# A change to a kernel

A Trainium2 kernel in Tile for eight cores. Each change is traced through the code before it is run; then its result is given, and at the end why.

## The inputs

From the reference program:

~~~python
kernel_name = 'mk_seq_preln_d1_jaxref_r8_f2696e'
_drawn_inputs = setup_float32
def setup_float32(seed: int=0):
    np.random.seed(seed)
    _w = jnp.asarray
    def _L0_attn_setup():
        import jax, jax.numpy as jnp
        import numpy as np
        NUM_HEADS = 16
        HIDDEN = 128
        HEAD = HIDDEN // NUM_HEADS
        key = jax.random.key(0)
        k1, k2 = jax.random.split(key)
        embeddings = jax.random.normal(k1, (4, 256, HIDDEN), dtype=jnp.float32)
        w_qkv = jax.random.normal(k2, (HIDDEN, 3 * HIDDEN), dtype=jnp.float32) * (1.0 / np.sqrt(HIDDEN))
        return {'embeddings': embeddings, 'w_qkv': w_qkv}
    _L0_attn_in = _L0_attn_setup()
    def _L0_ffn_setup():
        import jax, jax.numpy as jnp
        import numpy as np
        EPS = 1e-09
        key = jax.random.key(0)
        k1, k2, k3, k4 = jax.random.split(key, 4)
        B, T, H, D, E = (2, 256, 128, 128, 8)
        x = jax.random.normal(k1, (B, T, H), dtype=jnp.float32)
        gate_w = jax.random.normal(k2, (E, H), dtype=jnp.float32) * 0.02
        gate_up_proj = jax.random.normal(k3, (E, H, 2 * D), dtype=jnp.float32) * 0.02
        down_proj = jax.random.normal(k4, (E, D, H), dtype=jnp.float32) * 0.02
        return {'x': x, 'gate_w': gate_w, 'gate_up_proj': gate_up_proj, 'down_proj': down_proj}
    _L0_ffn_in = _L0_ffn_setup()
    _d = {'L0_attn_embeddings': _L0_attn_in['embeddings'], 'L0_attn_w_qkv': _L0_attn_in['w_qkv'], 'L0_ffn_gate_w': _L0_ffn_in['gate_w'], 'L0_ffn_gate_up_proj': _L0_ffn_in['gate_up_proj'], 'L0_ffn_down_proj': _L0_ffn_in['down_proj']}
    _x0 = _d['L0_attn_embeddings']
    _d['L0_attn_embeddings'] = jax.random.normal(jax.random.fold_in(jax.random.key(0), 1), (16, 512, 128), dtype=_x0.dtype)
    del _x0
    return _d
def setup_float32(seed=0):
    import zlib
    import numpy as np
    out = dict(_drawn_inputs(seed))
    spreads = {}
    factors = {'L0_ffn_gate_w': 8.0, 'L0_ffn_gate_up_proj': 8.0, 'L0_ffn_down_proj': 8.0}
    for name, (base, spread) in spreads.items():
        noise = np.random.default_rng([zlib.crc32(name.encode()), seed]).standard_normal(out[name].shape)
        drawn = base * np.exp(spread * noise) if base else spread * noise
        out[name] = jnp.asarray(drawn.astype(out[name].dtype))
    for name, factor in factors.items():
        out[name] = (out[name] * factor).astype(out[name].dtype)
    return out
def setup_inputs():
    return {k: jnp.asarray(v).astype(jnp.bfloat16) for k, v in setup_float32(0).items()}
~~~

## The kernel

This version passes the check below.

~~~python
import math
import concourse.bass as bass
from concourse import mybir
from concourse.masks import make_identity
F32 = mybir.dt.float32
BF16 = mybir.dt.bfloat16
ACT = mybir.ActivationFunctionType
ALU = mybir.AluOpType
AX = mybir.AxisListType
ENG = mybir.EngineType
NCORE = 8
H = 16
D = 8
HID = 128
NE = 8
SCALE = 1.0 / math.sqrt(128.0)
GROUPS = [list(range(8))]
F2MAX = 40.0
EPS = 1e-9
BLOCKS = [(0, 0, 2), (0, 2, 2), (1, 0, 2), (1, 2, 1), (1, 3, 1)]
def input_shard_spec():
    return {"L0_attn_embeddings": (("core_a", "core_b", "hbm"), None, None)}
def kernel(tc, ins, outs):
    nc = tc.nc
    x_d = ins["L0_attn_embeddings"]
    w_d = ins["L0_attn_w_qkv"]
    gw_d = ins["L0_ffn_gate_w"]
    gu_d = ins["L0_ffn_gate_up_proj"]
    dp_d = ins["L0_ffn_down_proj"]
    out_d = outs[0]
    PSUM = bass.MemoryType.PSUM
    DRAM = bass.MemoryType.DRAM
    with (
        tc.tile_pool(name="const", bufs=1) as cp,
        tc.tile_pool(name="work", bufs=2) as wp,
        tc.tile_pool(name="pt", bufs=5) as pp,
        tc.tile_pool(name="dr", bufs=2, space=DRAM) as drp,
        tc.tile_pool(name="ps_s", bufs=2, space=PSUM) as ps_s,
        tc.tile_pool(name="ps_f", bufs=2, space=PSUM) as ps_f,
        tc.tile_pool(name="ps_o", bufs=1, space=PSUM) as ps_o,
        tc.tile_pool(name="ps_m", bufs=1, space=PSUM) as ps_m,
    ):
        x_sb = cp.tile([128, 2, 4, HID], BF16, name="x_sb")
        xr = x_d.rearrange("b (p t) h -> p b t h", t=4)
        nc.sync.dma_start(out=x_sb[:, 0], in_=xr[:, 0])
        w_sb = cp.tile([128, 384], BF16, name="w_sb")
        nc.scalar.dma_start(out=w_sb[:], in_=w_d[:, :])
        nc.sync.dma_start(out=x_sb[:, 1], in_=xr[:, 1])
        gw_sb = cp.tile([NE, HID], BF16, name="gw_sb")
        nc.sync.dma_start(out=gw_sb[:], in_=gw_d[:, :])
        gu_sb = cp.tile([128, NE, 256], BF16, name="gu_sb")
        nc.sync.dma_start(out=gu_sb[:], in_=gu_d.rearrange("e h q -> h e q"))
        dp_sb = cp.tile([128, NE, HID], BF16, name="dp_sb")
        nc.sync.dma_start(out=dp_sb[:], in_=dp_d.rearrange("e q h -> q e h"))
        warm = cp.tile([128, 512], BF16, name="warm")
        epsb = cp.tile([128, 1], F32, name="epsb")
        epsq = cp.tile([128, 1], F32, name="epsq")
        thr = cp.tile([1, 1], F32, name="thr")
        nhalf = cp.tile([128, 8], F32, name="nhalf")
        vaug = cp.tile([128, 2, 4, H, 9], BF16, name="vaug")
        vsafe = cp.tile([128, 2, 4, H, 9], BF16, name="vsafe")
        idb = cp.tile([128, 128], BF16, name="idb")
        idf = cp.tile([128, 128], F32, name="idf")
        mask = cp.tile([128, H], F32, name="mask")
        bd = cp.tile([128, H, D], F32, name="bd")
        xres = cp.tile([128, 2, 4, HID], F32, name="xres")
        nc.vector.memset(warm[:], 0.0)
        nc.vector.memset(epsb[:], 1e-5)
        nc.vector.memset(thr[:], -F2MAX)
        nc.vector.memset(nhalf[:], -0.5)
        nc.vector.memset(vaug[:, :, :, :, 8:9], 1.0)
        def head_select(t, pat):
            nc.gpsimd.memset(t, 1.0)
            nc.gpsimd.affine_select(
                out=t, in_=t, compare_op=ALU.is_ge, fill=0.0, base=0,
                pattern=[[-8, H]] + pat, channel_multiplier=1,
            )
            nc.gpsimd.affine_select(
                out=t, in_=t, compare_op=ALU.is_ge, fill=0.0, base=7,
                pattern=[[8, H]] + pat, channel_multiplier=-1,
            )
        head_select(mask[:], [])
        head_select(bd[:], [[0, D]])
        make_identity(nc, idb[:])
        nc.gpsimd.tensor_copy(xres[:, 0], x_sb[:, 0])
        nc.gpsimd.tensor_copy(xres[:, 1], x_sb[:, 1])
        kT = [cp.tile([128, 512], BF16, name=f"kT{b}") for b in range(2)]
        qT = [cp.tile([128, 512], BF16, name=f"qT{b}") for b in range(2)]
        qm = [[cp.tile([128, 512], BF16, name=f"qm{b}_{h}") for h in range(H)] for b in range(2)]
        xnT = [cp.tile([128, 512], BF16, name=f"xnT{b}") for b in range(2)]
        gwT = cp.tile([128, NE], F32, name="gwT")
        def warm_pe(n):
            for _ in range(n):
                wps = ps_s.tile([128, 512], F32, name="wps", tag="s")
                nc.tensor.matmul(wps[:], warm[:, 0:128], warm[:], start=True, stop=True)
        def guard_gram():
            gp = ps_f.tile([128, 2, 128], F32, name="gp", tag="f")
            for i in range(2):
                wi = w_sb[:, i * 128 : (i + 1) * 128]
                nc.tensor.matmul(gp[:, i], wi, wi, start=True, stop=True)
            g0 = wp.tile([128, 128], F32, name="g0")
            nc.scalar.copy(g0[:], gp[:, 0])
            return gp, g0
        def guard_norms(gp, g0):
            g1 = wp.tile([128, 128], F32, name="g1")
            nc.vector.tensor_tensor(out=g1[:], in0=g0[:], in1=gp[:, 1], op=ALU.mult)
            g2 = wp.tile([128, 128], F32, name="g2")
            gr = wp.tile([128, 1], F32, name="gr")
            nc.vector.scalar_tensor_tensor(
                out=g2[:], in0=g1[:], scalar=1.0, in1=bd[:].rearrange("p h d -> p (h d)"),
                op0=ALU.mult, op1=ALU.mult, accum_out=gr[:],
            )
            fp = ps_f.tile([1, H], F32, name="fp", tag="f")
            nc.tensor.matmul(fp[:], gr[:], mask[:], start=True, stop=True)
            return fp
        def guard_flag(fp):
            scr = wp.tile([1, H], F32, name="scr")
            flag = wp.tile([1, 1], F32, name="flag")
            nc.scalar.activation(scr[:], fp[:], ACT.Relu, bias=thr[:], accum_out=flag[:])
            return flag
        def safe_attention():
            sp = wp
            xnTs = cp.tile([128, 2, 512], BF16, name="xnTs")
            kTs = cp.tile([128, 2, 512], BF16, name="kTs")
            qTs = cp.tile([128, 2, 512], BF16, name="qTs")
            att = cp.tile([128, 2, 4, HID], F32, name="att")
            nc.gpsimd.memset(vsafe[:], 1.0)
            for b in range(2):
                for t in range(4):
                    xt = x_sb[:, b, t, :]
                    junk = sp.tile([128, HID], F32, name="junk")
                    xc = sp.tile([128, HID], F32, name="xc")
                    nm = sp.tile([128, 1], F32, name="nm")
                    var = sp.tile([128, 1], F32, name="var")
                    xn = sp.tile([128, HID], BF16, name="xns")
                    nc.scalar.activation(junk[:], xt, ACT.Copy, scale=-1.0 / HID, accum_out=nm[:])
                    nc.scalar.activation(xc[:], xt, ACT.Identity, bias=nm[:])
                    nc.scalar.activation(
                        junk[:], xc[:], ACT.Square, scale=1.0 / math.sqrt(HID), accum_out=var[:]
                    )
                    nc.gpsimd.tensor_scalar(var[:], var[:], 1e-5, None, op0=ALU.add)
                    nc.gpsimd.tensor_tensor(out=var[:], in0=var[:], in1=nhalf[:, 0:1], op=ALU.pow)
                    nc.gpsimd.tensor_scalar(xn[:], xc[:], var[:, 0:1], None, op0=ALU.mult)
                    tp = ps_m.tile([128, 128], BF16, name="tps", tag="m")
                    nc.tensor.transpose(tp[:], xn[:], idb[:])
                    nc.scalar.copy(xnTs[:, b, t * 128 : (t + 1) * 128], tp[:])
                for dst, c0 in ((qTs, 0), (kTs, 128)):
                    pr = ps_f.tile([128, 512], F32, name="prs", tag="f")
                    nc.tensor.matmul(
                        pr[:], w_sb[:, c0 : c0 + 128], xnTs[:, b, :], start=True, stop=True
                    )
                    nc.scalar.copy(dst[:, b, :], pr[:])
                vp = ps_f.tile([128, 4, H, D], F32, name="vps", tag="f")
                for t in range(4):
                    nc.tensor.matmul(
                        vp[:, t], xnTs[:, b, t * 128 : (t + 1) * 128], w_sb[:, 256:384],
                        start=True, stop=True,
                    )
                nc.scalar.copy(vsafe[:, b, :, :, 0:8], vp[:])
            with tc.For_i(0, H, 1) as h:
                for b in range(2):
                    qh = sp.tile([128, 512], BF16, name="qhs")
                    mh = sp.tile([128, 1], F32, name="mhs")
                    vh = sp.tile([128, 4, 9], BF16, name="vhs")
                    oh = sp.tile([128, 4, D], F32, name="ohs")
                    nc.gpsimd.tensor_copy(mh[:], mask[:, bass.ds(h, 1)])
                    nc.gpsimd.tensor_copy(vh[:], vsafe[:, b, :, bass.ds(h, 1), :])
                    nc.gpsimd.tensor_scalar(qh[:], qTs[:, b, :], mh[:, 0:1], None, op0=ALU.mult)
                    for t in range(4):
                        s_ps = ps_f.tile([128, 512], F32, name="sps", tag="f")
                        nc.tensor.matmul(
                            s_ps[:], qh[:, t * 128 : (t + 1) * 128], kTs[:, b, :],
                            start=True, stop=True,
                        )
                        sc = sp.tile([128, 512], F32, name="scs")
                        nc.scalar.mul(sc[:], s_ps[:], SCALE)
                        ng = sp.tile([128, 1], F32, name="ngs")
                        nc.vector.tensor_reduce(out=ng[:], in_=sc[:], op=ALU.max, axis=AX.X)
                        nc.vector.tensor_scalar(ng[:], ng[:], -1.0, None, op0=ALU.mult)
                        p = sp.tile([128, 512], BF16, name="pss")
                        nc.scalar.activation(p[:], sc[:], ACT.Exp, bias=ng[:])
                        tp = ps_m.tile([128, 512], BF16, name="tps", tag="m")
                        for kc in range(4):
                            ks = slice(kc * 128, (kc + 1) * 128)
                            nc.tensor.transpose(tp[:, ks], p[:, ks], idb[:])
                        pT = sp.tile([128, 512], BF16, name="pTs")
                        nc.scalar.copy(pT[:], tp[:])
                        op = ps_o.tile([128, 9], F32, name="ops", tag="o")
                        for kc in range(4):
                            nc.tensor.matmul(
                                op[:], pT[:, kc * 128 : (kc + 1) * 128], vh[:, kc, :],
                                start=(kc == 0), stop=(kc == 3),
                            )
                        dr = sp.tile([128, 1], F32, name="drs")
                        nc.vector.reciprocal(dr[:], op[:, 8:9])
                        nc.vector.tensor_scalar(
                            oh[:, t, :], op[:, 0:8], dr[:, 0:1], None, op0=ALU.mult
                        )
                    nc.gpsimd.tensor_copy(
                        att[:, b].rearrange("p t (h d) -> p t h d", d=D)[:, :, bass.ds(h, 1), :],
                        oh[:].unsqueeze(2),
                    )
            nc.gpsimd.tensor_tensor(out=xres[:], in0=xres[:], in1=att[:], op=ALU.add)
            nc.gpsimd.memset(w_sb[:], 0.0)
        def ln_stats(src, nt):
            st = wp.tile([128, nt, 6], F32, name=f"st{nt}")
            mv = wp.tile([128, nt, 2], F32, name=f"mv{nt}")
            for t in range(nt):
                nc.vector.bn_stats(st[:, t, :], src[:, t, :])
            for t in range(nt):
                nc.vector.bn_aggr(mv[:, t, :], st[:, t, :])
            return mv
        def ln_rstd_pool(mv, nt):
            rs = wp.tile([128, nt], F32, name=f"rs{nt}")
            nc.gpsimd.tensor_scalar(rs[:], mv[:, :, 1], 1e-5, None, op0=ALU.add)
            nc.gpsimd.tensor_tensor(out=rs[:], in0=rs[:], in1=nhalf[:, :nt], op=ALU.pow)
            return rs
        def ln_rstd_act(mv, nt):
            rs = wp.tile([128, nt], F32, name=f"rs{nt}")
            nc.scalar.activation(rs[:], mv[:, :, 1], ACT.Sqrt, bias=epsb[:])
            nc.vector.reciprocal(rs[:], rs[:])
            return rs
        def ln_apply(xn, src, mv, rs, t, eng):
            eng.tensor_scalar(
                xn, src, mv[:, t, 0:1], rs[:, t : t + 1], op0=ALU.subtract, op1=ALU.mult
            )
        class StageA:
            def __init__(self, b):
                self.b = b
            def stats(self):
                self.mv = ln_stats(x_sb[:, self.b], 4)
            def rstd(self):
                self.rs = (ln_rstd_act if self.b == 0 else ln_rstd_pool)(self.mv, 4)
            def apply(self):
                self.xn = wp.tile([128, 4, HID], BF16, name="xn")
                for t in (0, 2, 1, 3) if self.b == 0 else range(4):
                    ln_apply(
                        self.xn[:, t, :], x_sb[:, self.b, t, :], self.mv, self.rs, t,
                        nc.gpsimd if self.b == 0 and t >= 2 else nc.vector,
                    )
            def trans(self):
                tp = ps_m.tile([128, 512], BF16, name="tp", tag="m")
                for t in range(4):
                    nc.tensor.transpose(tp[:, t * 128 : (t + 1) * 128], self.xn[:, t, :], idb[:])
                self.tp = tp
            def trans_copy(self):
                nc.vector.tensor_copy(xnT[self.b][:], self.tp[:])
            def qk(self):
                b = self.b
                self.qp = ps_m.tile([128, 512], F32, name="qp", tag="m")
                nc.tensor.matmul(self.qp[:], w_sb[:, 0:128], xnT[b][:], start=True, stop=True)
                self.kp = ps_f.tile([128, 512], F32, name="kp", tag="f")
                nc.tensor.matmul(self.kp[:], w_sb[:, 128:256], xnT[b][:], start=True, stop=True)
            def q_copy(self, sl):
                nc.vector.tensor_copy(qT[self.b][:, sl], self.qp[:, sl])
            def k_copy(self, copy, sl):
                copy(kT[self.b][:, sl], self.kp[:, sl])
            def v(self):
                self.vp = ps_f.tile([128, 4, H, D], F32, name="vp", tag="f")
                for t in range(4):
                    nc.tensor.matmul(
                        self.vp[:, t], xnT[self.b][:, t * 128 : (t + 1) * 128], w_sb[:, 256:384],
                        start=True, stop=True,
                    )
            def v_copy(self):
                nc.vector.tensor_copy(vaug[:, self.b, :, :, 0:8], self.vp[:])
        LO, HI, ALL = slice(0, 256), slice(256, 512), slice(0, 512)
        def make_mask(b, h, eng, sl):
            eng.tensor_scalar(
                qm[b][h][:, sl], qT[b][:, sl], mask[:, h : h + 1], 1.0, op0=ALU.mult, op1=ALU.mult
            )
        def attn_slot(blk, i, o_ps):
            b, t0, nt = BLOCKS[blk]
            q0, nq = t0 * 128, nt * 128
            nh = 2 // nt
            heads = [i * nh + j for j in range(nh)]
            s_ps = ps_s.tile([128, nh, 4, nq], F32, name=f"s_ps{nt}", tag="s")
            for j, h in enumerate(heads):
                for kc in range(4):
                    nc.tensor.matmul(
                        s_ps[:, j, kc], kT[b][:, kc * 128 : (kc + 1) * 128],
                        qm[b][h][:, q0 : q0 + nq], start=True, stop=True,
                    )
            p = pp.tile([128, nh, 4, nq], BF16, name=f"p{nt}", tag="p")
            nc.scalar.activation(p[:], s_ps[:], ACT.Exp, scale=SCALE)
            def pv():
                for j, h in enumerate(heads):
                    for qt in range(nt):
                        for kc in range(4):
                            nc.tensor.matmul(
                                o_ps[:, qt, h, :], p[:, j, kc, qt * 128 : (qt + 1) * 128],
                                vaug[:, b, kc, h, :],
                                start=(h == 0 and qt == 0 and kc == 0), stop=(kc == 3),
                                skip_group_check=True,
                            )
            return pv
        class Post:
            def __init__(self, blk, o_ps, last):
                self.b, self.t0, self.nt = BLOCKS[blk]
                self.o_ps, self.last = o_ps, last
                self.tok = self.nt * 128
                self.ne = 2 // self.nt
                self.gu, self.gs, self.gm, self.tbs = {}, {}, {}, {}
            def norm(self):
                nt, o_ps = self.nt, self.o_ps
                rec = wp.tile([128, nt, H], F32, name=f"rec{nt}")
                nc.vector.reciprocal(rec[:], o_ps[:, :, :, 8])
                ctx = wp.tile([128, nt, H, D], F32, name=f"ctx{nt}")
                nc.vector.tensor_tensor(
                    out=ctx[:], in0=o_ps[:, :, :, 0:8],
                    in1=rec[:].unsqueeze(3).to_broadcast([128, nt, H, D]), op=ALU.mult,
                )
                self.x1 = wp.tile([128, nt, HID], F32, name=f"x1{nt}", bufs=3)
                nc.vector.tensor_tensor(
                    out=self.x1[:], in0=ctx[:].rearrange("p t h d -> p t (h d)"),
                    in1=xres[:, self.b, self.t0 : self.t0 + nt, :], op=ALU.add,
                )
                self.mv = ln_stats(self.x1, nt)
                self.rs = ln_rstd_pool(self.mv, nt)
            def ln2(self):
                nt = self.nt
                self.h2 = h2 = wp.tile([128, nt, HID], F32, name=f"h2{nt}")
                for t in range(nt):
                    ln_apply(h2[:, t, :], self.x1[:, t, :], self.mv, self.rs, t, nc.vector)
            def ln2_t(self, ts):
                nt, h2 = self.nt, self.h2
                if 0 in ts:
                    self.hp = ps_m.tile([128, nt * 128], F32, name=f"hp{nt}", tag="m")
                hp = self.hp
                for t in ts:
                    nc.tensor.transpose(hp[:, t * 128 : (t + 1) * 128], h2[:, t, :], idf[:])
                if nt - 1 in ts:
                    self.h2T32 = wp.tile([128, nt * 128], F32, name=f"h2T32{nt}")
                    nc.vector.tensor_copy(self.h2T32[:], hp[:])
                    self.h2T = wp.tile([128, nt * 128], BF16, name=f"h2T{nt}")
                    nc.vector.tensor_copy(self.h2T[:], self.h2T32[:])
            def logits(self, ts):
                nt = self.nt
                bc = [128, nt, NE]
                if 0 in ts:
                    self.lg = ps_m.tile([128, nt, NE], F32, name=f"lg{nt}", tag="m")
                lg = self.lg
                for t in ts:
                    nc.tensor.matmul(
                        lg[:, t, :], self.h2T32[:, t * 128 : (t + 1) * 128], gwT[:],
                        start=True, stop=True,
                    )
                if nt - 1 not in ts:
                    return
                mx = wp.tile([128, nt], F32, name=f"mx{nt}")
                nc.vector.tensor_reduce(out=mx[:], in_=lg[:], op=ALU.max, axis=AX.X)
                self.sh = wp.tile(bc, F32, name=f"sh{nt}")
                nc.vector.tensor_tensor(
                    out=self.sh[:], in0=lg[:], in1=mx[:].unsqueeze(2).to_broadcast(bc),
                    op=ALU.subtract,
                )
            def rexp(self):
                self.pe = wp.tile([128, self.nt, NE], F32, name=f"pe{self.nt}")
                nc.scalar.activation(self.pe[:], self.sh[:], ACT.Exp)
            def route(self):
                nt, pe = self.nt, self.pe
                bc = [128, nt, NE]
                top = wp.tile([128, nt, 8], F32, name=f"top{nt}")
                for t in range(nt):
                    nc.vector.max(out=top[:, t, :], in_=pe[:, t, :])
                sm = wp.tile([128, nt], F32, name=f"sm{nt}")
                nc.vector.tensor_reduce(out=sm[:], in_=pe[:], op=ALU.add, axis=AX.X)
                e2 = wp.tile([128, nt], F32, name=f"e2{nt}")
                nc.vector.tensor_tensor(
                    out=e2[:], in0=top[:, :, 0], in1=top[:, :, 1], op=ALU.add
                )
                nc.vector.memset(top[:, :, 2:8], -1.0)
                nc.vector.scalar_tensor_tensor(
                    out=sm[:], in0=sm[:], scalar=EPS, in1=e2[:], op0=ALU.mult, op1=ALU.add
                )
                rem = wp.tile(bc, F32, name=f"rem{nt}")
                for t in range(nt):
                    nc.vector.match_replace(
                        out=rem[:, t, :], in_to_replace=top[:, t, :],
                        in_values=pe[:, t, :], imm_value=0.0,
                    )
                nc.vector.scalar_tensor_tensor(
                    out=sm[:], in0=sm[:], scalar=EPS, in1=e2[:], op0=ALU.mult, op1=ALU.add
                )
                sel = wp.tile(bc, F32, name=f"sel{nt}")
                nc.vector.tensor_tensor(out=sel[:], in0=pe[:], in1=rem[:], op=ALU.subtract)
                nc.vector.reciprocal(sm[:], sm[:])
                self.r = wp.tile([128, NE, nt], BF16, name=f"r{nt}")
                nc.vector.scalar_tensor_tensor(
                    out=self.r[:].rearrange("p e t -> p t e"), in0=sel[:], scalar=0.5,
                    in1=sm[:].unsqueeze(2).to_broadcast(bc),
                    op0=ALU.mult, op1=ALU.mult,
                )
                self.c = wp.tile([128, NE, self.tok], BF16, name=f"c{nt}")
            def rbc_dma(self):
                nt = self.nt
                rt = ps_m.tile([NE * nt, 128], BF16, name=f"rt{nt}", tag="m")
                nc.tensor.transpose(rt[:], self.r[:].rearrange("p e t -> p (e t)"), idb[:])
                rts = wp.tile([NE * nt, 128], BF16, name=f"rts{nt}")
                nc.vector.tensor_copy(rts[:], rt[:])
                rd = drp.tile([NE * nt, 128], BF16, name=f"rd{nt}")
                nc.sync.dma_start(out=rd[:], in_=rts[:])
                self.rb = wp.tile([128, NE, self.tok], BF16, name=f"rb{nt}")
                nc.sync.dma_start(
                    out=self.rb[:].rearrange("p e q -> p (e q)"),
                    in_=rd[:].rearrange("a q -> (a q)").unsqueeze(0).to_broadcast([128, NE * self.tok]),
                )
            def rbc_pe(self):
                nt = self.nt
                per = 4 // nt
                self.rb = wp.tile([128, NE, self.tok], BF16, name=f"rb{nt}")
                for i in range(NE // per):
                    es = slice(i * per, (i + 1) * per)
                    rb = ps_f.tile([128, per, self.tok], F32, name=f"rbp{nt}", tag="f")
                    for e in range(per):
                        for t in range(nt):
                            nc.tensor.matmul(
                                rb[:, e, t * 128 : (t + 1) * 128],
                                self.r[:, i * per + e, t : t + 1].to_broadcast([128, 128]), idb[:],
                                start=True, stop=True,
                            )
                    nc.scalar.copy(self.rb[:, es, :], rb[:])
            def gu_mm(self, i, w, gu=None):
                ne, tok = self.ne, self.tok
                if w == 0:
                    if gu is None:
                        gu = ps_f.tile([128, 2, ne, tok], F32, name=f"gu{self.nt}", tag="f")[:]
                    self.gu[i] = gu
                for j in range(ne):
                    nc.tensor.matmul(
                        self.gu[i][:, w, j], gu_sb[:, i * ne + j, w * 128 : (w + 1) * 128],
                        self.h2T[:], start=True, stop=True,
                    )
            def glu_mul(self, i):
                ne, tok, gu = self.ne, self.tok, self.gu[i]
                if i % 2 == 0:
                    self.gs[i // 2] = wp.tile([128, 2, ne, tok], BF16, name="gs", tag="gs", bufs=4)
                    self.gm[i // 2] = wp.tile([128, 2, ne, tok], BF16, name="gm", tag="gm", bufs=4)
                gs, gm = self.gs[i // 2][:, i % 2], self.gm[i // 2][:, i % 2]
                nc.vector.tensor_copy(gs, gu[:, 0])
                nc.vector.tensor_tensor(out=gm, in0=gs, in1=gu[:, 1], op=ALU.mult)
            def glu(self, j):
                ne, tok = self.ne, self.tok
                th = wp.tile([128, 2, ne, tok], BF16, name="th", tag="th", bufs=3)
                nc.scalar.activation(th[:], self.gs[j][:], ACT.Tanh, scale=0.5)
                self.tbs[j] = wp.tile([128, 2, ne, tok], BF16, name="tb", tag="tb", bufs=6)
                nc.vector.scalar_tensor_tensor(
                    out=self.tbs[j][:], in0=th[:], scalar=1.0, in1=self.gm[j][:],
                    op0=ALU.add, op1=ALU.mult,
                )
            def wide(self, j):
                ne, tok = 2 * self.ne, self.tok
                gu = ps_s.tile([128, 2, ne, tok], F32, name=f"guw{self.nt}", tag="s")
                for w in range(2):
                    for e in range(ne):
                        nc.tensor.matmul(
                            gu[:, w, e], gu_sb[:, j * ne + e, w * 128 : (w + 1) * 128],
                            self.h2T[:], start=True, stop=True,
                        )
                th = wp.tile([128, ne, tok], BF16, name="thw", tag="thw", bufs=2)
                nc.scalar.activation(th[:], gu[:, 0], ACT.Tanh, scale=0.5)
                ub = wp.tile([128, ne, tok], BF16, name="ubw", tag="ubw", bufs=2)
                nc.scalar.copy(ub[:], gu[:, 1])
                ta = wp.tile([128, ne, tok], BF16, name="taw", tag="taw", bufs=2)
                nc.vector.scalar_tensor_tensor(
                    out=ta[:], in0=th[:], scalar=1.0, in1=gu[:, 0], op0=ALU.add, op1=ALU.mult
                )
                tb = wp.tile([128, 2, self.ne, tok], BF16, name="tb", tag="tb", bufs=6)
                self.tbs[j] = tb
                nc.vector.tensor_tensor(
                    out=tb[:].rearrange("p a e q -> p (a e) q"), in0=ta[:], in1=ub[:], op=ALU.mult
                )
            def scale(self, i, eng):
                n = 2 * self.ne
                sl = slice(i * n, (i + 1) * n)
                eng.tensor_tensor(
                    out=self.c[:, sl, :], in0=self.tbs[i][:].rearrange("p a e q -> p (a e) q"),
                    in1=self.rb[:, sl, :], op=ALU.mult,
                )
            def down(self):
                for t in range(self.nt):
                    self.down_mm(t, 0, NE)
                self.emit()
            def down_part(self, i0, i1):
                for i in range(i0, min(i1, self.nt * NE)):
                    self.down_mm(i // NE, i % NE, i % NE + 1)
            def down_mm(self, t, e0, e1):
                nt = self.nt
                if t == 0 and e0 == 0:
                    pool, tag = (ps_o, "o") if self.last else (ps_m, "m")
                    self.dn = pool.tile([128, nt, HID], F32, name=f"dn{nt}", tag=tag)
                for e in range(e0, e1):
                    nc.tensor.matmul(
                        self.dn[:, t, :], self.c[:, e, t * 128 : (t + 1) * 128], dp_sb[:, e, :],
                        start=(e == 0), stop=(e == NE - 1),
                    )
            def emit(self):
                nt, dn = self.nt, self.dn
                ob = wp.tile([128, nt * HID], BF16, name=f"ob{nt}")
                nc.vector.tensor_tensor(
                    out=ob[:], in0=self.x1[:].rearrange("p t h -> p (t h)"),
                    in1=dn[:].rearrange("p t h -> p (t h)"), op=ALU.add,
                )
                every = wp.tile([128, NCORE, nt * HID], BF16, name=f"every{nt}")
                with tc.collective(replica_groups=GROUPS, shared_outs=[every[:]], sems=1) as cc:
                    (recv,) = cc.sems
                    inc = cc.remote_dma_broadcast_einops(
                        every[:], ob[:], remote_sem=recv, repeat="R p f -> S p R f"
                    )
                    cc.wait_inc(recv, inc, acquire=[every[:]])
                ov = out_d.rearrange("(r b) (p t) h -> b p r t h", b=2, t=4)
                nc.sync.dma_start(
                    out=ov[self.b, :, :, self.t0 : self.t0 + nt, :],
                    in_=every[:].rearrange("p r (t h) -> p r t h", h=HID),
                )
        a0, a1 = StageA(0), StageA(1)
        with tc.manual_schedule():
            nc.scalar.activation(epsq[:], epsb[:], ACT.Sqrt)
            warm_pe(5)
            gp, g0 = guard_gram()
            warm_pe(3)
            a0.stats()
            fp = guard_norms(gp, g0)
            a0.rstd()
            flag = guard_flag(fp)
            warm_pe(1)
            a0.apply()
            a0.trans()
        unsafe = nc.values_load(
            flag[:].bitcast(mybir.dt.int32), engines=(ENG.PE, ENG.Activation, ENG.DVE, ENG.Pool, ENG.SP)
        )
        with tc.If(unsafe > 0):
            safe_attention()
        slots = [(blk, i) for blk in range(len(BLOCKS)) for i in range(8 * BLOCKS[blk][2])]
        pending = []
        sched = {}
        hold = set()
        late = []
        LATE = max(i for i, blk in enumerate(BLOCKS[:-1]) if blk[2] == 2)
        def at(s, f, pri=1):
            sched.setdefault(s, []).append((pri, f))
        def run_at(s):
            for _, f in sorted(sched.pop(s, []), key=lambda e: e[0]):
                f()
        def gw():
            gwp = ps_m.tile([128, NE], BF16, name="gwp", tag="m")
            nc.tensor.transpose(gwp[:], gw_sb[:], idb[0:NE, 0:NE])
            nc.vector.tensor_copy(gwT[:], gwp[:])
        with tc.manual_schedule():
            warm_pe(2)
            a0.trans_copy()
            a0.qk()
            warm_pe(2)
            a0.k_copy(nc.scalar.copy, LO)
            a0.k_copy(nc.scalar.copy, HI)
            a0.q_copy(LO)
            make_mask(0, 0, nc.vector, LO)
            make_mask(0, 1, nc.vector, LO)
            make_identity(nc, idf[:])
            at(0, lambda: (a0.v(), a0.q_copy(HI), make_mask(0, 2, nc.vector, LO), make_mask(0, 3, nc.vector, LO), a0.v_copy()))
            for h in range(4, H):
                at(h - 3, lambda h=h: make_mask(0, h, nc.vector, LO))
            at(1, a1.stats)
            at(2, a1.rstd)
            at(4, a1.apply)
            at(5, a1.trans)
            at(6, a1.trans_copy)
            at(7, a1.qk)
            at(8, lambda: a1.q_copy(ALL))
            at(9, lambda: a1.k_copy(nc.vector.tensor_copy, ALL))
            at(10, a1.v)
            at(11, a1.v_copy)
            at(12, gw)
            for h in range(H):
                at(3 + h // 2, lambda h=h: make_mask(0, h, nc.gpsimd, HI))
                at(11 + h, lambda h=h: make_mask(1, h, nc.gpsimd, ALL))
            for s, (blk, i) in enumerate(slots):
                nt = BLOCKS[blk][2]
                if i == 0:
                    o_ps = ps_o.tile([128, nt, H, 9], F32, name=f"o_ps{nt}", tag="o")
                pv = attn_slot(blk, i, o_ps)
                pending.append(pv)
                n = 0 if s in hold else 1 if len(pending) < 4 else 2
                while n and len(pending) > 2:
                    pending.pop(0)()
                    n -= 1
                run_at(s)
                if i == 8 * nt - 1 and blk < len(BLOCKS) - 1:
                    P = Post(blk, o_ps, blk >= LATE)
                    hold.update({s + 3, s + 4})
                    at(s + 2, P.norm, 0)
                    if nt == 1:
                        at(s + 5, P.ln2, 0)
                        at(s + 8, lambda P=P: P.ln2_t([0]), 2)
                        at(s + 9, lambda P=P: P.logits([0]), 0)
                        late.append(P)
                        continue
                    at(s + 5, P.ln2, 0)
                    at(s + 7, lambda P=P: P.ln2_t(list(range(P.nt))), 0)
                    for t in range(nt):
                        at(s + 9 + t, lambda P=P, t=t: P.logits([t]), 0)
                    at(s + 10, P.rexp)
                    at(s + 13, P.route, 2)
                    nu = 4 * nt
                    for g in range(nu):
                        k = s + 9 + ((7 * g) // 4 if blk < LATE else g)
                        at(k, lambda P=P, g=g: (P.gu_mm(g, 0), P.gu_mm(g, 1), P.glu_mul(g)))
                        if g % 2:
                            at(k + 2, lambda P=P, g=g: P.glu(g // 2))
                    if blk >= LATE:
                        at(s + 16, P.rbc_dma)
                        late.append(P)
                    else:
                        at(s + 16, P.rbc_dma)
                        for g in range(nu // 2):
                            at(s + 22 + g, lambda P=P, g=g: P.scale(g, nc.gpsimd))
                        for j in range(4):
                            at(s + 28 + j, lambda P=P, j=j: P.down_part(4 * j, 4 * j + 4))
                        at(s + 32, P.emit)
            for k in sorted(sched):
                run_at(k)
            for pv in pending:
                pv()
        P = Post(len(BLOCKS) - 1, o_ps, True)
        P.norm()
        P.ln2()
        P.ln2_t(list(range(P.nt)))
        P.logits(list(range(P.nt)))
        P.rexp()
        for j in range(2 * P.nt):
            P.wide(j)
        P.route()
        P.rbc_pe()
        for Q in late[::-1]:
            if Q.nt == 1:
                Q.rexp()
                for j in range(2):
                    Q.wide(j)
                Q.route()
                Q.rbc_pe()
            for j in range(2 * Q.nt):
                Q.scale(j, nc.vector)
            Q.down()
        for j in range(2 * P.nt):
            P.scale(j, nc.vector)
        P.down()
~~~

## The check

Each version is built for the chip and then run in the instruction-level simulator with its race detector on. The run must end, and the outputs must be finite and agree with the reference within bounds. A version can fail by a data race, a semaphore race, a deadlock, NaN or inf, wrong values, a read of memory that it has not written, or a refusal by the build. The simulator fills memory that was never written with NaN and refuses most reads of bytes that still belong to an earlier tile. Tile gives a tile its slot at its first write; tiles of one tag take their slots in the order in which the code first writes them, while other ready work may be reordered; a deadlock over slots is found when the kernel is built.

## Change 1, to the kernel above

~~~diff
--- before.py
+++ after.py
@@ -300,7 +300,7 @@
                 self.o_ps, self.last = o_ps, last
                 self.tok = self.nt * 128
                 self.ne = 2 // self.nt
-                self.gu, self.gs, self.gm, self.tbs = {}, {}, {}, {}
+                self.gu, self.gs, self.gm, self.tbs, self.th, self.ub = {}, {}, {}, {}, {}, {}
             def norm(self):
                 nt, o_ps = self.nt, self.o_ps
                 rec = wp.tile([128, nt, H], F32, name=f"rec{nt}")
@@ -322,7 +322,7 @@
                 self.h2 = h2 = wp.tile([128, nt, HID], F32, name=f"h2{nt}")
                 for t in range(nt):
                     ln_apply(h2[:, t, :], self.x1[:, t, :], self.mv, self.rs, t, nc.vector)
-            def ln2_t(self, ts):
+            def ln2_t(self, ts, act=False):
                 nt, h2 = self.nt, self.h2
                 if 0 in ts:
                     self.hp = ps_m.tile([128, nt * 128], F32, name=f"hp{nt}", tag="m")
@@ -330,10 +330,13 @@
                 for t in ts:
                     nc.tensor.transpose(hp[:, t * 128 : (t + 1) * 128], h2[:, t, :], idf[:])
                 if nt - 1 in ts:
+                    self.h2T = wp.tile([128, nt * 128], BF16, name=f"h2T{nt}")
+                    if act:
+                        nc.scalar.copy(self.h2T[:], hp[:])
                     self.h2T32 = wp.tile([128, nt * 128], F32, name=f"h2T32{nt}")
                     nc.vector.tensor_copy(self.h2T32[:], hp[:])
-                    self.h2T = wp.tile([128, nt * 128], BF16, name=f"h2T{nt}")
-                    nc.vector.tensor_copy(self.h2T[:], self.h2T32[:])
+                    if not act:
+                        nc.vector.tensor_copy(self.h2T[:], self.h2T32[:])
             def logits(self, ts):
                 nt = self.nt
                 bc = [128, nt, NE]
@@ -405,11 +408,12 @@
                     out=self.rb[:].rearrange("p e q -> p (e q)"),
                     in_=rd[:].rearrange("a q -> (a q)").unsqueeze(0).to_broadcast([128, NE * self.tok]),
                 )
-            def rbc_pe(self):
+            def rbc_pe(self, lo=0, hi=99):
                 nt = self.nt
                 per = 4 // nt
-                self.rb = wp.tile([128, NE, self.tok], BF16, name=f"rb{nt}")
-                for i in range(NE // per):
+                if lo == 0:
+                    self.rb = wp.tile([128, NE, self.tok], BF16, name=f"rb{nt}")
+                for i in range(lo, min(hi, NE // per)):
                     es = slice(i * per, (i + 1) * per)
                     rb = ps_f.tile([128, per, self.tok], F32, name=f"rbp{nt}", tag="f")
                     for e in range(per):
@@ -449,18 +453,26 @@
                     op0=ALU.add, op1=ALU.mult,
                 )
             def wide(self, j):
+                self.wide_mm(j)
+                self.wide_act(j)
+                self.wide_dve(j)
+            def wide_mm(self, j):
                 ne, tok = 2 * self.ne, self.tok
-                gu = ps_s.tile([128, 2, ne, tok], F32, name=f"guw{self.nt}", tag="s")
+                self.gu[j] = gu = ps_s.tile([128, 2, ne, tok], F32, name=f"guw{self.nt}", tag="s")
                 for w in range(2):
                     for e in range(ne):
                         nc.tensor.matmul(
                             gu[:, w, e], gu_sb[:, j * ne + e, w * 128 : (w + 1) * 128],
                             self.h2T[:], start=True, stop=True,
                         )
-                th = wp.tile([128, ne, tok], BF16, name="thw", tag="thw", bufs=2)
+            def wide_act(self, j):
+                ne, tok, gu = 2 * self.ne, self.tok, self.gu[j]
+                self.th[j] = th = wp.tile([128, ne, tok], BF16, name="thw", tag="thw", bufs=4)
                 nc.scalar.activation(th[:], gu[:, 0], ACT.Tanh, scale=0.5)
-                ub = wp.tile([128, ne, tok], BF16, name="ubw", tag="ubw", bufs=2)
+                self.ub[j] = ub = wp.tile([128, ne, tok], BF16, name="ubw", tag="ubw", bufs=4)
                 nc.scalar.copy(ub[:], gu[:, 1])
+            def wide_dve(self, j):
+                ne, tok, gu, th, ub = 2 * self.ne, self.tok, self.gu[j], self.th[j], self.ub[j]
                 ta = wp.tile([128, ne, tok], BF16, name="taw", tag="taw", bufs=2)
                 nc.vector.scalar_tensor_tensor(
                     out=ta[:], in0=th[:], scalar=1.0, in1=gu[:, 0], op0=ALU.add, op1=ALU.mult
@@ -478,22 +490,20 @@
                     in1=self.rb[:, sl, :], op=ALU.mult,
                 )
             def down(self):
-                for t in range(self.nt):
-                    self.down_mm(t, 0, NE)
+                self.down_part(0, NE)
                 self.emit()
-            def down_part(self, i0, i1):
-                for i in range(i0, min(i1, self.nt * NE)):
-                    self.down_mm(i // NE, i % NE, i % NE + 1)
-            def down_mm(self, t, e0, e1):
+            def down_part(self, e0, e1):
                 nt = self.nt
-                if t == 0 and e0 == 0:
+                if e0 == 0:
                     pool, tag = (ps_o, "o") if self.last else (ps_m, "m")
                     self.dn = pool.tile([128, nt, HID], F32, name=f"dn{nt}", tag=tag)
                 for e in range(e0, e1):
-                    nc.tensor.matmul(
-                        self.dn[:, t, :], self.c[:, e, t * 128 : (t + 1) * 128], dp_sb[:, e, :],
-                        start=(e == 0), stop=(e == NE - 1),
-                    )
+                    for t in range(nt):
+                        nc.tensor.matmul(
+                            self.dn[:, t, :], self.c[:, e, t * 128 : (t + 1) * 128],
+                            dp_sb[:, e, :], start=(e == 0 and t == 0), stop=(e == NE - 1),
+                            skip_group_check=True,
+                        )
             def emit(self):
                 nt, dn = self.nt, self.dn
                 ob = wp.tile([128, nt * HID], BF16, name=f"ob{nt}")
@@ -591,8 +601,8 @@
                     at(s + 2, P.norm, 0)
                     if nt == 1:
                         at(s + 5, P.ln2, 0)
-                        at(s + 8, lambda P=P: P.ln2_t([0]), 2)
-                        at(s + 9, lambda P=P: P.logits([0]), 0)
+                        at(s + 7, lambda P=P: P.ln2_t([0]), 2)
+                        at(s + 8, lambda P=P: P.logits([0]), 0)
                         late.append(P)
                         continue
                     at(s + 5, P.ln2, 0)
@@ -608,39 +618,50 @@
                         if g % 2:
                             at(k + 2, lambda P=P, g=g: P.glu(g // 2))
                     if blk >= LATE:
-                        at(s + 16, P.rbc_dma)
                         late.append(P)
                     else:
                         at(s + 16, P.rbc_dma)
                         for g in range(nu // 2):
                             at(s + 22 + g, lambda P=P, g=g: P.scale(g, nc.gpsimd))
                         for j in range(4):
-                            at(s + 28 + j, lambda P=P, j=j: P.down_part(4 * j, 4 * j + 4))
-                        at(s + 32, P.emit)
+                            at(s + 26 + j, lambda P=P, j=j: P.down_part(2 * j, 2 * j + 2))
+                        at(s + 30, P.emit)
+            L, M = late
+            P = Post(len(BLOCKS) - 1, o_ps, True)
+            for pv in pending:
+                pv()
+            P.norm()
             for k in sorted(sched):
                 run_at(k)
-            for pv in pending:
-                pv()
-        P = Post(len(BLOCKS) - 1, o_ps, True)
-        P.norm()
-        P.ln2()
-        P.ln2_t(list(range(P.nt)))
-        P.logits(list(range(P.nt)))
-        P.rexp()
-        for j in range(2 * P.nt):
-            P.wide(j)
-        P.route()
-        P.rbc_pe()
-        for Q in late[::-1]:
-            if Q.nt == 1:
-                Q.rexp()
-                for j in range(2):
-                    Q.wide(j)
-                Q.route()
-                Q.rbc_pe()
-            for j in range(2 * Q.nt):
-                Q.scale(j, nc.vector)
-            Q.down()
-        for j in range(2 * P.nt):
-            P.scale(j, nc.vector)
-        P.down()
+            M.rexp()
+            M.wide_mm(0)
+            M.wide_mm(1)
+            M.wide_act(0)
+            M.route()
+            L.rbc_pe(0, 2)
+            P.ln2()
+            P.ln2_t([0], act=True)
+            M.wide_dve(0)
+            P.logits([0])
+            M.wide_act(1)
+            P.rexp()
+            P.wide_mm(0)
+            P.wide_act(0)
+            M.wide_dve(1)
+            P.wide_mm(1)
+            P.wide_act(1)
+            P.wide_dve(0)
+            P.route()
+            M.rbc_pe()
+            P.wide_dve(1)
+            M.scale(0, nc.vector)
+            M.scale(1, nc.vector)
+            M.down()
+            P.rbc_pe()
+            P.scale(0, nc.vector)
+            P.scale(1, nc.vector)
+            P.down()
+            L.rbc_pe(2, 4)
+            for j in range(4):
+                L.scale(j, nc.gpsimd)
+            L.down()
~~~

### Trace

1. Hunks in order.
- `Post.__init__`: adds dicts `th`, `ub`.
- `ln2_t`: `act` flag; `h2T` may be written by ScalarE from `hp` (tag "m").
- `rbc_pe(lo, hi)`: `rb` made only at `lo == 0`; PSUM tag "f".
- `wide` becomes `wide_mm` (tag "s"), `wide_act` (`thw`, `ubw`, bufs 2 to 4) and `wide_dve` (`taw`, `tb`).
- `down_part`: experts outer, tokens inner, one `start` per tile.
- M's `ln2_t`/`logits` one slot earlier; the `blk >= LATE` `rbc_dma` removed; `down_part` at s+26..s+29, `emit` at s+30.
- Tail: moved inside `with tc.manual_schedule():`, new order for L (block 2), M (block 3), P (block 4); `L.scale` on gpsimd, last.

2. `ln2_t`: is `h2T` written before its reads? With `act=False`, `h2T32` is copied from `hp`, then `h2T` from `h2T32`. With `act=True`, `nc.scalar.copy(self.h2T[:], hp[:])` writes it, ahead of `P.wide_mm(0)`. ScalarE and VectorE then both read the bank of `hp`. The Trainium skill's PSUM page makes even two readers of one bank collide, but these are ordinary Tile accesses and Tile serializes same-bank pairs. Closed.

3. `down_part`: do the two token groups destroy each other? `dn` for nt=2 is 2*128*4 = 1024 bytes, in one bank. The matmul e=0,t=0 has start and clears the bank's bits; e=0,t=1 has no start, finds its columns' bits clear and overwrites. A middle trip, e=3, adds at both t; e=7 stops. The Trainium skill's PSUM page gives this idiom: the flag only on the first matmul issued, with disjoint columns. Calls `down_part(0,2)` through `(6,8)` cover experts 0..7 once, and `down_part(0, NE)` does so at the end. Values hold.

4. Slot times in the loop. Blocks end at s = 15, 31, 47, 55, 63. Block 0 scales at 37..40, runs down at 41..44 and emits at 45. Each scale covers two experts, and down call j uses experts 2j and 2j+1, all scaled by s+25.
   Does `dn` (tag "m", one buffer) overlap another "m" tile? Block 1's `lg` is written at 40 and 41, where `logits` has priority 0 and so precedes `down_part` with priority 1. Block 1's `rt` comes at 47, after emit at 45. Block 1's `dn` runs 57..61; L's second `logits` at 57 has priority 0; M's `hp` is at 62 and `lg` at 63. No overlap.

5. The end of the loop. Remaining `pv()` calls finish `o_ps` of block 4, then `P.norm()` reads it. The only leftover key is 65, `L.glu(3)`, since g=7 has k=63. M's logits were at 63, so `M.rexp()` has its `sh`. Tag "o" then goes `o_ps`, M.dn, P.dn, L.dn, each evacuated by its norm or emit before the next first write. Fine.

6. Tag "s", two buffers. M0 and M1 hold both. `P.wide_mm(0)` follows `M.wide_dve(0)`, the last reader of M0, and `P.wide_mm(1)` follows `M.wide_dve(1)`. `thw` and `ubw` hold M0, M1, P0, P1 in four buffers. The extra space is 4 tiles of 4*128*2 = 1 KiB, small. Tag "f": each `rbc_pe` tile is copied out by ScalarE in the same trip, so it recycles.

7. `rb` of L: `L.rbc_pe(0, 2)` creates it and fills experts 0..3 (per = 2); `L.rbc_pe(2, 4)` fills 4..7 before `L.scale`. The source `L.r` was written by `route` at 60, so dropping `rbc_dma` leaves no unwritten read.

8. Tag "tb", `bufs=6`, untouched by the diff. Who holds slots in the tail? Blocks 0 and 1 use four each, released by their scales at 37..40 and 53..56. L writes four, at 59, 61, 63 and 65, released only by `L.scale(j, nc.gpsimd)`. `M.wide_dve(0)` takes the fifth and `M.wide_dve(1)` the sixth. `P.wide_dve(0)` needs a seventh.
   Which reader frees one? `M.scale(0, nc.vector)` stands after `P.wide_dve(1)` on VectorE itself, so it cannot come first in the written order. The other releases are `M.scale(1, nc.vector)`, right after it, and the four `L.scale` calls at the end of the code.

9. Can `L.scale(0, nc.gpsimd)` run before `P.wide_dve(0)`? Its data would allow it: `tbs[0]` and `rb` experts 0..1 are ready after `L.rbc_pe(0, 2)`. GpSimd is another engine, so if only per-engine order binds, and nothing on that queue stands between, L0 and L1 could be freed in time, enough for P0 and P1.
   Two things stand against it. The tail is now under `manual_schedule`, so the reordering that let the earlier tail place L's scales ahead of other work is presumably gone. Also `M.down()` and `P.down()` emit collectives before `L.scale`; should their remote DMA use the GpSimd queue, `L.scale` waits behind `M.emit`, which needs `M.scale`, which waits behind `P.wide_dve(0)`. The printed lines do not show the engine of that remote DMA, nor how strictly `manual_schedule` orders across engines.

10. Did the old tail have the same excess? It also had L's four, P's two and M's two, eight in all. There it stood outside `manual_schedule`, and L's `rb` came early by `rbc_dma`, so VectorE could take L's scales, which were ready, before M's `wide`. That freedom covered the shortage. In the new code the written order has `P.wide_dve(0)` first, and no earlier instruction frees a slot.

11. Remaining places. `x11` has three buffers for two tiles; `h2T1`, `rb1`, `c1` have two for M and P. `c2` and `rb2` of L reuse block 0's slots, finished at 45. Nothing else holds more tiles than its buffers.

12. Weighing: values, PSUM bits and the other tags close. The shortage on "tb" is a fixed count, eight tiles over six slots, with every release written after the claim. The forecast is a slot deadlock found at build, with P's first `tb` waiting for a scale that follows it. The doubt is whether GpSimd's `L.scale` is allowed ahead, in which case the version would pass.

Verdict before the run: it deadlocks (chance of passing: 25 in 100).

### Result

The version deadlocked.

~~~text
concourse.bass_interp.DeadlockException: Deadlock detected!
Tile tb_2348 (needed by I-2349, InstTensorTensor from kernel.py::482) is waiting for a slot of tag 'tb' (without tag= or offset=, a tile's tag is its name) of pool 'work' (bufs=6); all of that tag's slots are held by tb_2029, tb_2132, tb_2198, tb_2236, tb_2302, tb_2331.
If the tiles on a line above must be live at the same time, raise bufs= for their tag or give some of them another tag.
Core 0, ins I-2351, InstMax from kernel.py::368 deadlocked waiting for instruction I-2349, InstTensorTensor from kernel.py::482 to start in instruction I-2351
Core 0, ins I-2353, InstTensorReduce from kernel.py::370 deadlocked waiting for instruction I-2351, InstMax from kernel.py::368 to start in instruction I-2353
Core 0, ins I-2355, InstTensorTensor from kernel.py::372 deadlocked waiting for instruction I-2351, InstMax from kernel.py::368 to complete in instruction I-2355
Core 0, ins I-2355, InstTensorTensor from kernel.py::372 deadlocked waiting for instruction I-2353, InstTensorReduce from kernel.py::370 to start in instruction I-2355
Core 0, ins I-2356, InstMemset from kernel.py::375 deadlocked waiting for instruction I-2351, InstMax from kernel.py::368 to complete in instruction I-2356
Core 0, ins I-2356, InstMemset from kernel.py::375 deadlocked waiting for instruction I-2355, InstTensorTensor from kernel.py::372 to start in instruction I-2356
Core 0, ins I-2357, InstTensorScalarPtr from kernel.py::376 deadlocked waiting for instruction I-2353, InstTensorReduce from kernel.py::370 to complete in instruction I-2357
Core 0, ins I-2357, InstTensorScalarPtr from kernel.py::376 deadlocked waiting for instruction I-2355, InstTensorTensor from kernel.py::372 to complete in instruction I-2357
Core 0, ins I-2357, InstTensorScalarPtr from kernel.py::376 deadlocked waiting for instruction I-2356, InstMemset from kernel.py::375 to start in instruction I-2357
[cut]
~~~

## Trying a fix

Step 8 found it: `tb_2348`, needed by I-2349 at `kernel.py::482`, is P's first `tb`, the seventh claim; the six holders are L's four and M's two. All eight are live at `P.wide_dve(1)`, so both `tb` allocations need `bufs=8`; this keeps the new order.

~~~diff
--- before.py
+++ after.py
@@ -448,5 +448,5 @@
                 th = wp.tile([128, 2, ne, tok], BF16, name="th", tag="th", bufs=3)
                 nc.scalar.activation(th[:], self.gs[j][:], ACT.Tanh, scale=0.5)
-                self.tbs[j] = wp.tile([128, 2, ne, tok], BF16, name="tb", tag="tb", bufs=6)
+                self.tbs[j] = wp.tile([128, 2, ne, tok], BF16, name="tb", tag="tb", bufs=8)
                 nc.vector.scalar_tensor_tensor(
                     out=self.tbs[j][:], in0=th[:], scalar=1.0, in1=self.gm[j][:],
@@ -478,5 +478,5 @@
                     out=ta[:], in0=th[:], scalar=1.0, in1=gu[:, 0], op0=ALU.add, op1=ALU.mult
                 )
-                tb = wp.tile([128, 2, self.ne, tok], BF16, name="tb", tag="tb", bufs=6)
+                tb = wp.tile([128, 2, self.ne, tok], BF16, name="tb", tag="tb", bufs=8)
                 self.tbs[j] = tb
                 nc.vector.tensor_tensor(
~~~

Eight slots cover L's four, M's two and P's two; no later claim follows. Two more tiles of 2*256*2 bytes add 2 KiB per partition, which the roughly 208 KiB usable should hold. The remaining risk is a second fault in the tail that the build had not reached, such as another tag or the collectives ahead of `L.scale`; the `s`, `f`, `m` and `o` tiles are each released before the next claim of their slot in the written order. Chance of passing: 88 in 100.

The patched version passed the check.

The run confirms that eight slots for `tb` let the build finish, and that no second fault hid behind the deadlock; the patched version was not run on a chip. The patch cures the fault and adds no order. It gives up 2 KiB of SBUF per partition and no part of the change. Both printed `tb` allocations carry the new count, and the code shows no further place to mend.

## Why change 1 failed

Where the order cannot be rearranged, a tag must have, at each first write of a tile, a slot for that tile and one for each earlier tile whose last reader has not yet come. A `tb` is freed by its last reader, the `scale` that takes it, and the new tail writes all eight remaining `scale` calls after P's last claim.

Before the change the tail stood outside `manual_schedule`, with L's `rb` supplied early by `rbc_dma`. Likely L's ready scales were moved ahead of other work, which hid the same excess.

On a chip. The build stops while the instructions are being ordered, so no program exists and nothing reaches a chip.

The trace in hindsight. The forecast was right. Step 8 decided it, and its count holds.

Step 9 left open whether `L.scale(0, nc.gpsimd)` might go first. The result settles that it did not, but not which of the two suggested obstacles stopped it. The strictness of `manual_schedule` and the queue of the remote DMA are not printed, so that part was a guess. Step 10's account of the old tail's reordering is likewise inferred. The patched version leaves the tail's order alone, so its pass decides neither question.

To carry over. When code moves under a manual schedule, count for each tag, at each first write in code order, the new tile and the earlier tiles whose last reader is still to come, and compare the count with `bufs`. An earlier pass may have depended on reordering that the move takes away.
